# A change to a kernel

A Trainium2 kernel in raw Bass. Each change is traced through the code before it is run; then its result is given, and at the end why.

## The inputs

From the reference program:

~~~python
kernel_name = 'mk_perceiver_d2_seqx_r4_a83f61'
~~~

The reference program's inputs, by name, type and shape:

~~~text
x: float32 [16, 64, 256]
ctx_1024: float32 [16, 1601, 256]
mask_B_ik0: int32 [16]
mask_Bx1xSxS2_fk0: float32 [16, 1, 64, 1601]
L0_xattn_Wq: float32 [256, 256]
L0_xattn_Wk: float32 [256, 256]
L0_xattn_Wv: float32 [256, 256]
L0_xattn_Wo: float32 [256, 256]
L0_attn_time_decay: float32 [256]
L0_attn_time_first: float32 [256]
L0_attn_Wk_t: float32 [256, 256]
L0_attn_Wv_t: float32 [256, 256]
L0_attn_Wr_t: float32 [256, 256]
L0_attn_Wk_c: float32 [1024, 256]
L0_attn_Wv_c: float32 [256, 1024]
L0_attn_Wr_c: float32 [256, 256]
L0_attn_ln1_g: float32 [256]
L0_attn_ln1_b: float32 [256]
L0_attn_ln2_g: float32 [256]
L0_attn_ln2_b: float32 [256]
L0_attn_mix_k: float32 [256]
L0_attn_mix_v: float32 [256]
L0_attn_mix_r: float32 [256]
L0_attn_cmix_k: float32 [256]
L0_attn_cmix_r: float32 [256]
L0_ffn_Wr: float32 [256, 8]
L0_ffn_W1: float32 [8, 256, 1024]
L0_ffn_b1: float32 [8, 1024]
L0_ffn_W2: float32 [8, 1024, 256]
L0_ffn_b2: float32 [8, 256]
L1_xattn_Wq: float32 [256, 256]
L1_xattn_bq: float32 [256]
L1_xattn_Wk: float32 [256, 256]
L1_xattn_bk: float32 [256]
L1_xattn_Wv: float32 [256, 256]
L1_xattn_bv: float32 [256]
L1_xattn_Wo: float32 [256, 256]
L1_xattn_bo: float32 [256]
L1_attn_Wq: float32 [256, 256]
L1_attn_Wk: float32 [256, 128]
L1_attn_Wv: float32 [256, 128]
L1_attn_Wo: float32 [256, 256]
L1_attn_lambda_q1: float32 [8]
L1_attn_lambda_k1: float32 [8]
L1_attn_lambda_q2: float32 [8]
L1_attn_lambda_k2: float32 [8]
L1_attn_rms_w: float32 [16]
L1_ffn_w_router: float32 [256]
L1_ffn_w_block: float32 [256, 256]
~~~

## The kernel

This version passes the check below. Parts that the changes do not touch are left out, as marked.

~~~python
from contextlib import ExitStack
import numpy as np
import concourse.bass as bass
from concourse import mybir
F32 = mybir.dt.float32
F32R = mybir.dt.float32r
ACT = mybir.ActivationFunctionType
ALU = mybir.AluOpType
AX = mybir.AxisListType
P = 128
NB, T, D, KEYS = 16, 64, 256, 1601
TOK = NB * T
NT = TOK // P
HALVES = D // P
BANK = 512
# ... lines 16 to 24 left out
    parts = []
    def put(name, a):
        a = np.asarray(a, np.float32)
        full = np.zeros((P, a.shape[1]), np.float32)
        full[:a.shape[0]] = a
        CONST[name] = (sum(x.shape[1] for x in parts), a.shape[1])
        parts.append(full)
# ... lines 32 to 51 left out
    return np.concatenate(parts, axis=1)
CONSTANTS = shape_constants()
class Chip:
    def __init__(self, nc):
        self.nc, self.used = nc, []
    def sem(self, name):
        self.used.append(self.nc.alloc_semaphore(name))
        return self.used[-1]
# ... lines 60 to 62 left out
        self.used = []
def after(eng, sem, count):
    if not isinstance(count, int) or count > 0:
        eng.wait_ge(sem, count)
def counted(eng, sem):
    at = [0]
    def link(ins):
        at[0] += 1
        ins.then_inc(sem, 1)
        eng.wait_ge(sem, at[0])
    return link
def split_products(nc, out, stat, mov, start, stop):
    (sh, sl), (mh, ml) = stat, mov
    nc.tensor.matmul(out, sh, mh, start=start, stop=False)
    nc.tensor.matmul(out, sh, ml, start=False, stop=False)
    return nc.tensor.matmul(out, sl, mh, start=False, stop=stop)
# ... lines 79 to 81 left out
        block = ctx.enter_context(nc.Block())
        @block.sync
        def _(sp):
            sp.dma_start(chip.x[:, :, :], dram["x"].rearrange("n p c -> p n c")).then_inc(loaded, 16)
            sp.dma_start(chip.const[:, :], dram["constants"]).then_inc(loaded, 16)
            sp.wait_ge(loaded, 32)
def norm_stage(nc, chip, x, y, yT, weights, affine=None, twice=False, more_sync=None, more_pool=None, tag=""):
    with ExitStack() as ctx:
        def sb(name, shape, dt=F32):
            return ctx.enter_context(nc.sbuf_tensor(name + tag, shape, dt))
        def sem(name):
            return chip.sem(name + tag)
# ... lines 94 to 97 left out
        chain, var_ready, std_ready, y_ready = (
            sem("norm_" + n) for n in ("chain", "var_ready", "std_ready", "y_ready"))
        turned, loaded = sem("norm_turned"), sem("norm_loaded")
        block = ctx.enter_context(nc.Block())
        rounds = [(x, y), (y, z)] if twice else [(x, y)]
        @block.sync
        def _(sp):
            for tile, view in weights:
                sp.dma_start(tile, view).then_inc(loaded, 16)
            if more_sync is not None:
                more_sync(sp)
            if weights:
                sp.wait_ge(loaded, 16 * len(weights))
        if more_pool is not None:
            @block.gpsimd
            def _(pool):
                more_pool(pool, loaded)
# ... lines 115 to 158 left out
def chan(w):
    return w.rearrange("(c p) n -> p c n", p=P)
# ... lines 161 to 164 left out
        block = ctx.enter_context(nc.Block())
        @block.sync
        def _(sp):
            cross.load(sp, 0, 2)
            cross.load(sp, 0, 3)
# ... lines 170 to 178 left out
        def _(dve):
            for h in range(HALVES):
                for q in range(2):
                    dve.wait_ge(done, 2 * h + q + 1)
                    nc.vector.tensor_scalar(qT[:, h, BANK * q:BANK * q + BANK], ps[2 * h + q][:, :],
                                            bq[:, h:h + 1], scale, ALU.add, ALU.mult)
        @block.scalar
        def _(act):
            for s in cross.stack:
                for j in range(4):
                    nc.scalar.activation(s[96:P, j, :], chip.cst("one")[96:P, :].to_broadcast([PW, KPAD]), ACT.Copy)
        @block.gpsimd
        def _(pool):
            cross.split(pool, 0, 2)
            cross.split(pool, 0, 3)
class Cross:
    def __init__(self, nc, chip, ctx, ctxT, tag):
        def sb(name, shape, dt=F32):
            return ctx.enter_context(nc.sbuf_tensor(name + tag, shape, dt))
        self.nc, self.ctxT = nc, ctxT
# ... lines 199 to 213 left out
        w, cols = self.width(j), slice(BANK * j, BANK * j + self.width(j))
# ... lines 215 to 250 left out
    RING = 3
# ... lines 252 to 256 left out
        def sb(name, shape, dt=F32):
            return ctx.enter_context(nc.sbuf_tensor(name + tag, shape, dt))
        def sem(name):
            return chip.sem(name + tag)
# ... lines 261 to 266 left out
        parts = sb("max_parts", [P, 4, 4])
# ... lines 268 to 285 left out
        block = ctx.enter_context(nc.Block())
        def even(chunk):
            return cross.width(chunk) + (cross.width(chunk) & 1)
        def rows(tile):
            return min(P, KEYS - P * tile)
# ... lines 291 to 631 left out
        ones = ctx.enter_context(nc.sbuf_tensor("ones" + tag, [1, P], F32))
        block = ctx.enter_context(nc.Block())
# ... lines 634 to 655 left out
def rwkv_stage(nc, chip, dram, tag):
    F = 4 * D
    FC = F // P
    with ExitStack() as ctx:
        def sb(name, shape, dt=F32):
            return ctx.enter_context(nc.sbuf_tensor(name + tag, shape, dt))
        y, shifted = sb("y", [P, NT, D]), sb("shifted", [P, HALVES, NB, T + 1])
        cols = {n: sb(n, [P, HALVES]) for n in ("ln1_g", "ln1_b", "ln2_g", "ln2_b", "time_first")}
# ... lines 664 to 668 left out
            def _(dve):
                nc.vector.memset(shifted[:, :, :, 0:1], 0.0)
# ... lines 671 to 677 left out
        norm_stage(nc, chip, chip.x, y, target, weights, affine=(cols["ln1_g"], cols["ln1_b"]), twice=True, tag=tag)
# ... lines 679 to 684 left out
        now, before = shifted[:, h, :, 1:T + 1], shifted[:, h, :, 0:T]
# ... lines 686 to 688 left out
def time_mix(nc, chip, y, shifted, mixes, first, wt, tag):
    EPS = 1e-8
    with ExitStack() as ctx:
        def sb(name, shape, dt=F32):
            return ctx.enter_context(nc.sbuf_tensor(name + tag, shape, dt))
        def sem(name):
            return chip.sem(name + tag)
        rest = sb("rest", [P, 5, HALVES])
        mixed, part = [sb(f"mixed{i}", [P, HALVES, TOK]) for i in range(3)], sb("part", [P, NB, T])
# ... lines 698 to 703 left out
        chain, mixed_ready, projected, kept = sem("chain"), sem("mixed_ready"), sem("projected"), sem("kept")
# ... lines 705 to 708 left out
        block = ctx.enter_context(nc.Block())
# ... lines 710 to 712 left out
        def _(dve):
# ... lines 714 to 764 left out
            for q in range(NT // 2):
                dve.wait_ge(wkv_turned, q + 1)
                rows = y[:, 2 * q:2 * q + 2, :]
                nc.vector.tensor_tensor(rows, rows, ps[q][:, :].rearrange("p (a c) -> p a c", c=D), ALU.add)
        @block.tensor
        def _(pe):
            for i, n in enumerate(("Wk_t", "Wv_t", "Wr_t")):
                pe.wait_ge(mixed_ready, i + 1)
                for h in range(HALVES):
                    for q in range(2):
                        bank = 4 * (i % 2) + 2 * h + q
# ... lines 776 to 790 left out
        def _(act):
            for i in range(3):
                for h in range(HALVES):
                    for q in range(2):
                        act.wait_ge(projected, 4 * i + 2 * h + q + 1)
                        nc.scalar.activation(kvr[i][:, h, BANK * q:BANK * q + BANK],
                                             ps[4 * (i % 2) + 2 * h + q][:, :],
                                             ACT.Sigmoid if i == 2 else ACT.Copy).then_inc(kept, 1)
            for h in range(HALVES):
                for t, before, f, after in ((e, e_in, ACT.Exp, e_out), (gap, gap_in, ACT.Exp, gap_out),
# ... lines 801 to 804 left out
                    nc.scalar.activation(t[:, :], t[:, :], f).then_inc(after, 1)
def channel_mix(nc, chip, y, shifted, mixes, wrc, wkc, wvc, tag):
    FC = wvc.shape[1]
    with ExitStack() as ctx:
        def sb(name, shape, dt=F32):
            return ctx.enter_context(nc.sbuf_tensor(name + tag, shape, dt))
        def sem(name):
            return chip.sem(name + tag)
        rest, part = sb("crest", [P, 5, HALVES]), sb("cpart", [P, NB, T])
        mixed = [sb(f"cmixed{i}", [P, HALVES, TOK]) for i in range(2)]
        hidden, gate = sb("hidden", [P, FC, TOK]), sb("gate", [P, NT, D])
        pk = [ctx.enter_context(nc.psum_tensor(f"ck{i}{tag}", [P, BANK], F32)) for i in range(4)]
        pv = [ctx.enter_context(nc.psum_tensor(f"cv{i}{tag}", [P, BANK], F32)) for i in range(4)]
        chain, mixed_ready, up, relu, squared = (sem("cchain"), sem("cmixed_ready"), sem("up"), sem("relu"),
                                                 sem("squared"))
        gated, gate_ready, down = sem("gated"), sem("gate_ready"), sem("down")
        block = ctx.enter_context(nc.Block())
        @block.vector
        def _(dve):
# ... lines 824 to 830 left out
            for n in range(NT):
                dve.wait_ge(gate_ready, n // 2 + 1)
                dve.wait_ge(down, 2 * (n // 2) + 2)
# ... lines 834 to 837 left out
        def _(pe):
            pe.wait_ge(mixed_ready, 1)
            for q in range(2):
                for f in range(FC):
# ... lines 842 to 847 left out
                    ins.then_inc(up, 1)
# ... lines 849 to 855 left out
            for n in range(NT):
                if n % 4 == 0:
                    pe.wait_ge(squared, FC * (n // 4 + 1))
                pe.wait_ge(gate_ready, n // 2 + 1)
                for f in range(FC):
                    ins = nc.tensor.matmul(pv[n // 2][:, D * (n % 2):D * (n % 2) + D], hidden[:, f, P * n:P * n + P],
                                           wvc[:, f, :], start=f == 0, stop=f == FC - 1)
                ins.then_inc(down, 1)
        @block.scalar
        def _(act):
            for u in range(2 * FC):
                act.wait_ge(up, u + 1)
                q, f = u // FC, u % FC
                nc.scalar.activation(hidden[:, f, BANK * q:BANK * q + BANK], pk[u % 4][:, :], ACT.Relu).then_inc(relu, 1)
            for i in range(4):
                act.wait_ge(gated, i + 1)
                nc.scalar.activation(gate[:, 2 * i:2 * i + 2, :], pv[i][:, :].rearrange("p (a c) -> p a c", c=D),
                                     ACT.Sigmoid).then_inc(gate_ready, 1)
        @block.gpsimd
        def _(pool):
            for u in range(2 * FC):
# ... lines 877 to 1093 stand in the diff
    with ExitStack() as ctx:
        def sb(name, shape, dt=F32):
            return ctx.enter_context(nc.sbuf_tensor(name + tag, shape, dt))
        def sem(name):
            return chip.sem(name + tag)
        yT, wo = sb("yT", [P, HALVES, TOK]), sb("wo", [P, HALVES, D])
        wq, wk, wv = sb("wq", [P, HALVES, 2 * D]), sb("wk", [P, HALVES, D]), sb("wv", [P, HALVES, P])
        lam, gain = sb("lam", [P, 4, HD]), sb("gain", [P, 2 * HD])
        with nc.sbuf_tensor("y" + tag, [P, NT, D], F32) as y:
            def all_rows(a):
                return a.rearrange("(o d) -> o d", o=1).to_broadcast([P, a.shape[0]])
            weights = [(wq[:, :, :], chan(dram["dWq"])), (wk[:, :, :], chan(dram["dWk"])),
                       (wv[:, :, :], chan(dram["L1_attn_Wv"])), (wo[:, :, :], chan(dram["dWo"])),
                       (gain[:, :], all_rows(dram["L1_attn_rms_w"]))]
            weights += [(lam[:, i, :], all_rows(dram["L1_attn_lambda_" + n])) for i, n in
                        enumerate(("q1", "k1", "q2", "k2"))]
# ... lines 1110 to 1113 left out
        with ExitStack() as c2:
            twice = c2.enter_context(nc.sbuf_tensor("twice" + tag, [P, HALVES, NB, 2, T], F32))
# ... lines 1116 to 1119 left out
            chain, projected, rotated, v_done, lam_in, lam_out, doubled = [
# ... lines 1121 to 1124 left out
            def _(pool):
                for c in range(HALVES):
                    src = yT[:, c, :].rearrange("p (b t) -> p b t", t=T)
                    for a in range(2):
                        nc.gpsimd.tensor_copy(twice[:, c, :, a, :], src).then_inc(doubled, 1)
            @block.tensor
            def _(pe):
                for i in range(3):
                    for q in range(2):
                        for sw in range(2):
                            bank = (4 * i + 2 * q + sw) % 8
# ... lines 1136 to 1153 left out
            def _(dve):
# ... lines 1155 to 1157 left out
                nc.vector.tensor_reduce(ls[:, 0:2], lp[:, :, :], AX.X, ALU.add).then_inc(lam_in, 1)
                for i in range(3):
                    for q in range(2):
                        bank = (4 * i + 2 * q) % 8
# ... lines 1162 to 1179 left out
            def _(act):
                act.wait_ge(lam_in, 1)
                nc.scalar.activation(ls[:, 0:2], ls[:, 0:2], ACT.Exp).then_inc(lam_out, 1)
# ... lines 1183 to 1188 left out
        with ExitStack() as c3:
            sq = c3.enter_context(nc.sbuf_tensor("sq" + tag, [P, NB, P], F32))
            ms = c3.enter_context(nc.sbuf_tensor("ms" + tag, [P, ALL], F32))
            pt = [c3.enter_context(nc.psum_tensor(f"ht{i}{tag}", [P, BANK], F32)) for i in range(4)]
            chain, squared, mean_ready, root, normed, turned = [
# ... lines 1194 to 1208 left out
            def _(dve):
# ... lines 1210 to 1219 left out
                nc.vector.tensor_tensor(groups(heads), groups(heads), gain[:, :].rearrange(
                    "p (o d) -> p o d", o=1).to_broadcast([P, ALL, 2 * HD]), ALU.mult).then_inc(normed, 1)
            @block.tensor
            def _(pe):
                pe.wait_ge(normed, 1)
                for b in range(NB):
                    ins = nc.tensor.transpose(pt[b // 4][:, P * (b % 4):P * (b % 4) + P], heads[:, b, :], chip.ident)
                    if b % 4 == 3:
                        ins.then_inc(turned, 1)
        output_stage(nc, chip, qT, wo, None, None, 0, tag)
def causal_maps(nc, chip, qT, kT, v, heads, unit_weight, tag):
    U, KV, HD = 16, 8, 8
    with ExitStack() as ctx:
        def sb(name, shape, dt=F32):
            return ctx.enter_context(nc.sbuf_tensor(name + tag, shape, dt))
        def sem(name):
            return chip.sem(name + tag)
# ... lines 1237 to 1243 left out
        pt = [ctx.enter_context(nc.psum_tensor(f"dt{i}{tag}", [P, BANK], F32)) for i in range(2)]
        po = [ctx.enter_context(nc.psum_tensor(f"do{i}{tag}", [P, BANK], F32)) for i in range(2)]
        blocks_ready, scored, shifted, exp_done, waits_passed = (sem("blocks_ready"), sem("scored"), sem("shifted"),
# ... lines 1247 to 1249 left out
        block = ctx.enter_context(nc.Block())
        def wide(a):
            return a.rearrange("p (u o) -> p u o", o=1).to_broadcast([P, U, T])
        def bodies(eng, body):
            body(0, 0)
            body(1, 1)
            with eng.Fori(1, NB // 2) as i:
                body(2 * i, 0)
                body(2 * i + 1, 1)
# ... lines 1259 to 1262 left out
            def passed(sem_, count):
                pool.wait_ge(sem_, count)
                pool.sem_inc(waits_passed, 1)
# ... lines 1266 to 1303 left out
            def body(b, par):
                scores(b, par)
                if known(b, 1):
                    values(b - 1, 1 - par)
# ... lines 1308 to 1315 left out
            def body(b, par):
                act.wait_ge(shifted, b + 1)
                nc.scalar.activation(sc[par][:, :, :], sc[par][:, :, :], ACT.Exp).then_inc(exp_done, 1)
                if known(b, 1):
                    move(b - 1, 1 - par)
# ... lines 1321 to 1348 left out
            def body(b, par):
                take(b, par)
                if known(b, 2):
                    keep(b - 2, par)
                if known(b, 1):
                    weigh(b - 1, 1 - par)
# ... lines 1355 to 1358 left out
def depths_stage(nc, chip, dram, tag):
    KEPT = float(int(T * 0.75))
    with ExitStack() as ctx:
        def sb(name, shape, dt=F32):
            return ctx.enter_context(nc.sbuf_tensor(name + tag, shape, dt))
        def sem(name):
            return chip.sem(name + tag)
        y, yT, w, wr = sb("y", [P, NT, D]), sb("yT", [P, HALVES, TOK]), sb("w", [P, HALVES, D]), sb("wr", [P, D])
# ... lines 1367 to 1374 left out
        chain, own_ready, spread, projected, gelus = [sem(n) for n in ("fchain", "own_ready", "spread", "fprojected",
                                                                       "gelus")]
        block = ctx.enter_context(nc.Block())
        def wide(t, n):
            return t[:, :].rearrange("p (n o) -> p n o", o=1).to_broadcast([P, NT, n])
        def table(name):
            return chip.cst(name).rearrange("p (o t) -> p o t", o=1).to_broadcast([P, NT, T])
# ... lines 1382 to 1393 left out
        def _(act):
            for i in range(4):
                act.wait_ge(projected, i + 1)
                nc.scalar.activation(out[:, 2 * i:2 * i + 2, :], pm[i][:, :].rearrange("p (a c) -> p a c", c=D),
                                     ACT.Gelu_apprx_tanh).then_inc(gelus, 1)
        @block.vector
        def _(dve):
# ... lines 1401 to 1404 left out
            nc.vector.tensor_tensor(own[:, :, :], table("own_column"), wide(score, T), ALU.mult).then_inc(own_ready, 1)
# ... lines 1406 to 1423 left out
def cross_stage(nc, chip, dram, layer, tag, mask):
    with ExitStack() as ctx:
        def sb(name, shape, dt=F32):
            return ctx.enter_context(nc.sbuf_tensor(name + tag, shape, dt))
# ... lines 1428 to 1430 left out
        w_step = chip.sem("w_step" + tag)
# ... lines 1432 to 1434 left out
        with ExitStack() as ctx2:
            split = [[ctx2.enter_context(nc.sbuf_tensor(n + tag, [P, HALVES, D], F32R))
                      for n in (w + "_hi", w + "_lo")] for w in ("wk", "wv")]
            with ExitStack() as ctx3:
                y, yT, wq, wk, wv = [ctx3.enter_context(nc.sbuf_tensor(n + tag, [P, *s], F32)) for n, s in
# ... lines 1440 to 1449 left out
                def early_splits(pool, loaded):
# ... lines 1451 to 1456 left out
                    for i, (w, (hi, lo)) in enumerate(zip((wk, wv), split)):
                        nc.gpsimd.tensor_copy(hi[:, :, :], w[:, :, :]).then_inc(w_step, 1)
                        pool.wait_ge(w_step, i + 1)
# ... lines 1460 to 1462 left out
                norm_stage(nc, chip, chip.x, y, lambda h, q: yT[:, h, BANK * q:BANK * q + BANK], weights,
                           more_sync=early_loads, more_pool=early_splits, tag=tag)
# ... lines 1465 to 1470 left out
        block = ctx.enter_context(nc.Block())
        @block.sync
        def _(sp):
            sp.dma_start(out.rearrange("n p c -> p n c"), chip.x[:, :, :]).then_inc(stored, 16)
            sp.wait_ge(stored, 16)
STAGES = "ABCDEF"
def build(nc, dram, out):
    with ExitStack() as ctx:
        chip = Chip(nc)
        chip.x = ctx.enter_context(nc.sbuf_tensor("x", [P, NT, D], F32))
        chip.const = ctx.enter_context(nc.sbuf_tensor("const", list(CONSTANTS.shape), F32))
        chip.cst = lambda name: chip.const[:, CONST[name][0]:CONST[name][0] + CONST[name][1]]
        chip.ident = chip.cst("ident")
# ... lines 1484 to 1488 left out
            rwkv_stage(nc, chip, dram, "_b")
            chip.end_stage()
        if "C" in STAGES:
            experts_stage(nc, chip, dram, "_c")
            chip.end_stage()
        if "D" in STAGES:
            cross_stage(nc, chip, dram, "L1_xattn_", "_d", dram["mask"])
            chip.end_stage()
        if "E" in STAGES:
            differential_stage(nc, chip, dram, "_e")
            chip.end_stage()
        if "F" in STAGES:
            depths_stage(nc, chip, dram, "_f")
        store(nc, chip, out)
COLUMNS = ["L0_attn_" + n for n in ("ln1_g", "ln1_b", "ln2_g", "ln2_b", "time_first", "mix_k", "mix_v", "mix_r",
# ... lines 1504 to 1510 stand in the diff
            o[k] = v
    for k in ("Wk_t", "Wv_t", "Wr_t", "Wk_c", "Wv_c", "Wr_c"):
        o["L0_attn_" + k] = a["L0_attn_" + k].T
    for k in ("Wq", "Wk", "Wv", "Wo"):
        o["L1_xattn_" + k] = a["L1_xattn_" + k].T
    for n in COLUMNS:
        o[n] = a[n].reshape(HALVES, P).T
    o["L0_ffn_b1"] = a["L0_ffn_b1"].reshape(8, 8, P).transpose(0, 2, 1)
    wq = a["L1_attn_Wq"].reshape(D, 8, 2, 2, 8).transpose(0, 2, 1, 3, 4)
    wk = a["L1_attn_Wk"].reshape(D, 8, 2, 8)
    swap = [4, 5, 6, 7, 0, 1, 2, 3]
    o["dWq"] = np.concatenate([wq.reshape(D, D), wq[..., swap].reshape(D, D)], axis=1)
    o["dWk"] = np.concatenate([wk.reshape(D, P), wk[..., swap].reshape(D, P)], axis=1)
    o["dWo"] = a["L1_attn_Wo"].reshape(8, 2, 16, D).transpose(1, 0, 2, 3).reshape(D, D)
    return {k: np.ascontiguousarray(v) for k, v in o.items()}
def kernel(**inputs):
# ... lines 1527 to 1530 left out
    dram = {k: nc.dram_tensor("in_" + k, v.shape, mybir.dt.from_np(v.dtype), kind="ExternalInput").ap()
# ... lines 1532 to 1535 left out
~~~

## The check

Each version is built for the chip and then run in the instruction-level simulator with its race detector on. The run must end, and the outputs must be finite and agree with the reference within bounds. A version can fail by a data race, a semaphore race, a deadlock, NaN or inf, wrong values, a read of memory that it has not written, or a refusal by the build. The simulator fills memory that was never written with NaN and refuses most reads of bytes that still belong to an earlier tile. The race detector takes semaphore waits and drains, with what follows from them, as order. Queue order serves between TensorE's matmuls and transposes, except in the row-tile case below; on another engine it does not order a compute instruction's write after an earlier compute instruction's read, whatever the distance. It also counts as data races, when nothing orders them, two engines on one PSUM bank and 32-partition quadrant, reads included; two matmuls from different row tiles of one tiling mode into one bank and quadrant; and two Pool instructions in which different Q7 cores both read or both write the same 16 partitions, the cores being counted from each operand's start partition. A wait on an engine's compute instruction covers its earlier compute instructions. Most reads of SBUF or PSUM bytes last written under another tensor's name are refused, padding included.

## Change 1, to the kernel above

~~~diff
--- before.py
+++ after.py
@@ -877,217 +877,310 @@
                 pool.wait_ge(relu, u + 1)
                 t = hidden[:, u % FC, BANK * (u // FC):BANK * (u // FC) + BANK]
                 nc.gpsimd.tensor_tensor(t, t, t, ALU.mult).then_inc(squared, 1)
+SLOTS, E, F = 15, 8, 1024
+FC = F // P
+TABLE = {}
+def dispatch_tables():
+    r = np.arange(P)
+    parts = []
+    def put(name, a):
+        a = np.asarray(a, np.float32) * np.ones((P, 1), np.float32)
+        TABLE[name] = (sum(x.shape[1] for x in parts), a.shape[1])
+        parts.append(a)
+    put("below", r[:, None] < r[None, :])
+    put("ones", np.ones((1, P)))
+    put("steps", [[128.0 * k for k in range(E)]])
+    put("lower", [[float(k < e) for e in range(E) for k in range(E)]])
+    put("slot", [[float(s) for s in range(SLOTS)]])
+    put("expert", [[float(e) for e in range(E)]])
+    put("place", [[float(c) for c in range(BANK)]])
+    put("chunk", [[float(BANK * k) for k in range(4)]])
+    put("own_place", 128.0 * np.arange(SLOTS)[None, :] + r[:, None])
+    return np.concatenate(parts, axis=1)
+TABLES = dispatch_tables()
 def experts_stage(nc, chip, dram, tag):
-    E, F = 8, 1024
-    FC = F // P
     w1_d, w2_d, b1_d = dram["L0_ffn_W1"], dram["L0_ffn_W2"], dram["L0_ffn_b1"]
     with ExitStack() as ctx:
         def sb(name, shape, dt=F32):
             return ctx.enter_context(nc.sbuf_tensor(name + tag, shape, dt))
         def sem(name):
             return chip.sem(name + tag)
-        yh, yl = sb("y_hi", [P, HALVES, TOK], F32R), sb("y_lo", [P, HALVES, TOK], F32R)
-        gate, b2 = sb("gate", [P, NT, E]), sb("b2", [E, D])
-        w1r, w2r = sb("w1_raw", [P, HALVES, F]), sb("w2_raw", [P, FC, D])
-        b1 = [sb(f"b1_{i}", [P, FC]) for i in range(2)]
-        w1 = [[sb(f"w1_{n}{i}", [P, HALVES, F], F32R) for n in ("hi", "lo")] for i in range(2)]
-        with ExitStack() as ctx2:
-            y, yT, wr = [ctx2.enter_context(nc.sbuf_tensor(n + tag, [P, *s], F32)) for n, s in
-                         (("y", [NT, D]), ("yT", [HALVES, TOK]), ("wr", [HALVES, E]))]
-            norm_stage(nc, chip, chip.x, y, lambda h, q: yT[:, h, BANK * q:BANK * q + BANK],
-                       [(wr[:, :, :], chan(dram["L0_ffn_Wr"])), (b2[:, :], dram["L0_ffn_b2"])], tag=tag)
-            route(nc, chip, yT, yh, yl, wr, gate, b2, tag)
-        w2 = [[sb(f"w2_{n}{i}", [P, FC, D], F32R) for n in ("hi", "lo")] for i in range(2)]
-        g = [sb(f"g{i}", [P, BANK]) for i in range(2)]
-        gh = [sb(f"g_hi{i}", [P, FC, BANK], F32R) for i in range(2)]
-        gl = [sb(f"g_lo{i}", [P, FC, BANK], F32R) for i in range(2)]
-        hid = [ctx.enter_context(nc.psum_tensor(f"hid{i}{tag}", [P, BANK], F32)) for i in range(4)]
-        out = [ctx.enter_context(nc.psum_tensor(f"eo{i}{tag}", [P, BANK], F32)) for i in range(4)]
-        w1_in, w2_in, w_step, w1_ready, w2_ready, b1_in, waits_passed = (
-            sem("w1_in"), sem("w2_in"), sem("w_step"), sem("w1_ready"), sem("w2_ready"), [sem("b1_in0"), sem("b1_in1")],
-            sem("waits_passed"))
-        hid_done, gelu_done, g_hi_done, g_ready = sem("hid_done"), sem("gelu_done"), sem("g_hi_done"), sem("g_ready")
-        out_done, added = sem("out_done"), sem("added")
-        block = ctx.enter_context(nc.Block())
-        def bodies(eng, body):
-            body(0, 0)
-            with eng.Fori(0, E // 2 - 1) as i:
-                body(2 * i + 1, 1)
-                body(2 * i + 2, 0)
-            body(E - 1, 1)
-        @block.sync
-        def _(sp):
-            def body(e, par):
-                after(sp, w1_ready, e)
-                sp.dma_start(w1r[:, :, :], w1_d[bass.ds(e, 1), :, :].rearrange("a (c p) n -> p (a c) n", p=P)
-                             ).then_inc(w1_in, 16)
-                after(sp, gelu_done, 16 * (e - 1))
-                sp.dma_start(b1[par][:, :], b1_d[bass.ds(e, 1), :, :].rearrange("a p f -> p (a f)")
-                             ).then_inc(b1_in[par], 16)
-                after(sp, w2_ready, e)
-                sp.dma_start(w2r[:, :, :], w2_d[bass.ds(e, 1), :, :].rearrange("a (f p) n -> p (a f) n", p=P)
-                             ).then_inc(w2_in, 16)
-            bodies(sp, body)
-        @block.gpsimd
-        def _(pool):
-            def passed(sem_, count):
-                pool.wait_ge(sem_, count)
-                pool.sem_inc(waits_passed, 1)
-            def body(e, par):
-                passed(w1_in, 16 * e + 16)
-                if not isinstance(e, int) or e >= 2:
-                    passed(hid_done, 16 * (e - 1))
-                nc.gpsimd.tensor_copy(w1[par][0][:, :, :], w1r[:, :, :]).then_inc(w_step, 1)
-                passed(w_step, 2 * e + 1)
-                nc.gpsimd.tensor_tensor(w1[par][1][:, :, :], w1r[:, :, :], w1[par][0][:, :, :].bitcast(F32),
-                                        ALU.subtract).then_inc(w1_ready, 1)
-                passed(w2_in, 16 * e + 16)
-                if not isinstance(e, int) or e >= 2:
-                    passed(out_done, 8 * (e - 1))
-                nc.gpsimd.tensor_copy(w2[par][0][:, :, :], w2r[:, :, :]).then_inc(w_step, 1)
-                passed(w_step, 2 * e + 2)
-                nc.gpsimd.tensor_tensor(w2[par][1][:, :, :], w2r[:, :, :], w2[par][0][:, :, :].bitcast(F32),
-                                        ALU.subtract).then_inc(w2_ready, 1)
-            bodies(pool, body)
-        @block.tensor
-        def _(pe):
-            def up(e, par, part):
-                pe.wait_ge(w1_ready, e + 1)
-                for f in range(FC):
-                    u = 16 * e + FC * part + f
-                    after(pe, gelu_done, u - 3)
-                    for c in range(HALVES):
-                        cols, toks = slice(P * f, P * f + P), slice(BANK * part, BANK * part + BANK)
-                        ins = split_products(nc, hid[f % 4][:, :], (w1[par][0][:, c, cols], w1[par][1][:, c, cols]),
-                                             (yh[:, c, toks], yl[:, c, toks]), c == 0, c == 1)
-                    ins.then_inc(hid_done, 1)
-            def down(e, par, part):
-                pe.wait_ge(w2_ready, e + 1)
-                pe.wait_ge(g_ready, 16 * e + FC * part + FC)
-                for t in range(4):
-                    k = 2 * e + part
-                    pe.wait_ge(added, 4 * k + t + 1)
-                    for f in range(FC):
-                        cols = slice(P * t, P * t + P)
-                        ins = split_products(nc, out[t][:, D * part:D * part + D],
-                                             (gh[part][:, f, cols], gl[part][:, f, cols]),
-                                             (w2[par][0][:, f, :], w2[par][1][:, f, :]), f == 0, f == FC - 1)
-                    ins.then_inc(out_done, 1)
-            def body(e, par):
-                up(e, par, 0)
-                if not (isinstance(e, int) and e == 0):
-                    down(e - 1, 1 - par, 1)
-                up(e, par, 1)
-                down(e, par, 0)
-            bodies(pe, body)
-            down(E - 1, 1, 1)
-        @block.scalar
-        def _(act):
-            def body(e, par):
-                act.wait_ge(b1_in[par], 8 * (e - par) + 16)
-                for part in range(2):
-                    for f in range(FC):
-                        u = 16 * e + FC * part + f
-                        act.wait_ge(hid_done, u + 1)
-                        after(act, g_ready, u - 1)
-                        nc.scalar.activation(g[f % 2][:, :], hid[f % 4][:, :], ACT.Gelu,
-                                             bias=b1[par][:, f:f + 1]).then_inc(gelu_done, 1)
-            bodies(act, body)
-        @block.vector
-        def _(dve):
-            dve.sem_inc(added, 4)
-            def add(e, part):
-                for t in range(4):
-                    k = 2 * e + part
-                    tile = chip.x[:, 4 * part + t, :]
-                    dve.wait_ge(out_done, 4 * k + t + 1)
-                    nc.vector.scalar_tensor_tensor(tile, out[t][:, D * part:D * part + D],
-                                                   gate[:, 4 * part + t, bass.ds(e, 1)], tile, ALU.mult,
-                                                   ALU.add).then_inc(added, 1)
-            def body(e, par):
-                for part in range(2):
-                    for f in range(FC):
-                        u = 16 * e + FC * part + f
-                        dve.wait_ge(gelu_done, u + 1)
-                        nc.vector.tensor_copy(gh[part][:, f, :], g[f % 2][:, :]).then_inc(g_hi_done, 1)
-                        dve.wait_ge(g_hi_done, u + 1)
-                        nc.vector.tensor_tensor(gl[part][:, f, :], g[f % 2][:, :], gh[part][:, f, :].bitcast(F32),
-                                                ALU.subtract).then_inc(g_ready, 1)
-                    if part:
-                        add(e, 0)
-                    elif not (isinstance(e, int) and e == 0):
-                        add(e - 1, 1)
-            bodies(dve, body)
-            add(E - 1, 1)
-def route(nc, chip, yT, yh, yl, wr, gate, b2, tag):
-    E = 8
+        y, yT, wr = sb("y", [P, NT, D]), sb("yT", [P, HALVES, TOK]), sb("wr", [P, HALVES, E])
+        tables, b1, b2 = sb("tables", [P, TABLES.shape[1]]), sb("b1", [P, E, FC]), sb("b2", [E, D])
+        w2, w2_in = sb("w2", [P, E * FC, D]), sem("w2_in")
+        def load_w2(sp):
+            for e in range(E):
+                sp.dma_start(w2[:, FC * e:FC * e + FC, :],
+                             w2_d[e:e + 1, :, :].rearrange("a (f p) n -> p (a f) n", p=P)).then_inc(w2_in, 16)
+        norm_stage(nc, chip, chip.x, y, lambda h, q: yT[:, h, BANK * q:BANK * q + BANK],
+                   [(wr[:, :, :], chan(dram["L0_ffn_Wr"])), (tables[:, :], dram["dispatch_tables"]),
+                    (b2[:, :], dram["L0_ffn_b2"]), (b1[:, :, :], b1_d.rearrange("e p f -> p e f"))],
+                   more_sync=load_w2, tag=tag)
+        dispatched_experts(nc, chip, y, yT, wr, tables, b1, b2, w1_d, w2, w2_in, tag)
+def dispatched_experts(nc, chip, y, yT, wr, tables, b1, b2, w1_d, w2, w2_in, tag):
+    CHUNKS, RING = 4, 3
     with ExitStack() as ctx:
         def sb(name, shape, dt=F32):
             return ctx.enter_context(nc.sbuf_tensor(name + tag, shape, dt))
         def sem(name):
             return chip.sem(name + tag)
-        logits, key, col = sb("logits", [P, NT, E]), sb("key", [P, NT, E]), [sb(f"col{i}", [P, NT]) for i in range(3)]
-        gT = sb("gT", [E, NT, P])
-        pl = ctx.enter_context(nc.psum_tensor("pl" + tag, [P, BANK], F32))
-        pt = [ctx.enter_context(nc.psum_tensor(f"pt{i}{tag}", [P, BANK], F32)) for i in range(2)]
-        pb = [ctx.enter_context(nc.psum_tensor(f"pb{i}{tag}", [P, BANK], F32)) for i in range(4)]
-        chain, logits_done, shifted_l, exps, gate_ready, gate_turned, gate_kept, bias_done, hi_done = [
-            sem(n) for n in ("rchain", "logits_done", "shifted_l", "exps", "gate_ready", "gate_turned", "gate_kept",
-                             "bias_done", "hi_done")]
+        yh, yl = sb("y_hi", [P, NT, D], F32R), sb("y_lo", [P, NT, D], F32R)
+        lg, key, tmp = sb("logits", [P, NT, E]), sb("key", [P, NT, E]), sb("tmp", [P, NT, E])
+        top, best, total, pmax, pos = [sb(n, [P, NT]) for n in ("top", "best", "total", "pmax", "pos")]
+        used, first, before_chunk = sb("used", [P, E]), sb("first", [P, E]), sb("pos_in_chunk", [P, CHUNKS, NT])
+        upto, which, which_int = sb("upto", [P, SLOTS, E]), sb("which", [P, SLOTS]), sb("which_int", [P, SLOTS], mybir.dt.int32)
+        b1_wide, b1_slot = sb("b1_wide", [P, SLOTS, FC * E]), sb("b1_slot", [P, SLOTS, FC])
+        keyT, diag, posT = sb("keyT", [E, NT, P]), sb("diag", [P, NT, P]), sb("posT", [P, TOK])
+        perm = [sb(f"perm{i}", [P, NT // 2, BANK], F32R) for i in range(2)]
+        permT = [sb(f"permT{i}", [P, TOK], F32R) for i in range(2)]
+        ysT = sb("sortedT", [P, HALVES, SLOTS * P])
+        w1 = [sb(f"w1_{i}", [P, HALVES, F]) for i in range(RING)]
+        g = [sb(f"g{i}", [P, FC, P]) for i in range(2)]
+        o = [[sb(f"o_{n}{i}", [P, D], F32R) for n in ("hi", "lo")] for i in range(2)]
+        misc = ctx.enter_context(nc.psum_tensor("misc" + tag, [P, BANK], F32))
+        hid = [ctx.enter_context(nc.psum_tensor(f"hid{i}{tag}", [P, BANK], F32)) for i in range(2)]
+        out = ctx.enter_context(nc.psum_tensor("eo" + tag, [P, D], F32))
+        comb = [ctx.enter_context(nc.psum_tensor(f"comb{i}{tag}", [P, BANK], F32)) for i in range(4)]
+        chain, hi_done, y_split = sem("chain"), sem("hi_done"), sem("y_split")
+        logits_done, shifted, exps, key_ready, counted_all = (
+            sem(n) for n in ("logits_done", "shifted", "exps", "key_ready", "counted_all"))
+        slots_ready, b1_ready, perm_ready, perm_used = (
+            sem(n) for n in ("slots_ready", "b1_ready", "perm_ready", "perm_used"))
+        key_turned, key_kept, diag_ready, pos_spread, pos_kept = (
+            sem(n) for n in ("key_turned", "key_kept", "diag_ready", "pos_spread", "pos_kept"))
+        sorted_done, sorted_kept = sem("sorted_done"), sem("sorted_kept")
+        w1_in = [sem(f"w1_in{i}") for i in range(RING)]
+        up_done, gelu_done, down_done, o_hi_done, o_ready = (
+            sem(n) for n in ("up_done", "gelu_done", "down_done", "o_hi_done", "o_ready"))
+        permT_ready, combined, added = sem("permT_ready"), sem("combined"), sem("added")
         block = ctx.enter_context(nc.Block())
-        def wide(t):
-            return t[:, :].rearrange("p (n o) -> p n o", o=1).to_broadcast([P, NT, E])
+        def table(name):
+            return tables[:, TABLE[name][0]:TABLE[name][0] + TABLE[name][1]]
+        def wide(t, n):
+            return t.rearrange("p (n o) -> p n o", o=1).to_broadcast([P, t.shape[1], n])
+        def rows(t, n):
+            return t.rearrange("p (o c) -> p o c", o=1).to_broadcast([P, n, t.shape[1]])
+        def places(k):
+            return min(BANK, SLOTS * P - BANK * k)
+        logits_bank, counts = misc[:, 0:NT * E], misc[:, NT * E:NT * E + (NT + 1) * E]
+        counts3 = counts.rearrange("p (n e) -> p n e", e=E)
+        @block.sync
+        def _(sp):
+            sp.wait_ge(slots_ready, 1)
+            for s in range(SLOTS):
+                e = sp.value_load(which_int[0:1, s:s + 1], min_val=0, max_val=E - 1)
+                after(sp, up_done, 8 * (s - RING) + 8)
+                sp.dma_start(w1[s % RING][:, :, :], w1_d[bass.ds(e, 1), :, :].rearrange("a (c p) n -> p (a c) n", p=P)
+                             ).then_inc(w1_in[s % RING], 16)
         @block.gpsimd
         def _(pool):
-            nc.gpsimd.tensor_copy(yh[:, :, :], yT[:, :, :]).then_inc(hi_done, 1)
+            nc.gpsimd.tensor_copy(yh[:, :, :], y[:, :, :]).then_inc(hi_done, 1)
             pool.wait_ge(hi_done, 1)
-            nc.gpsimd.tensor_tensor(yl[:, :, :], yT[:, :, :], yh[:, :, :].bitcast(F32), ALU.subtract)
+            nc.gpsimd.tensor_tensor(yl[:, :, :], y[:, :, :], yh[:, :, :].bitcast(F32), ALU.subtract).then_inc(y_split, 1)
         @block.tensor
         def _(pe):
+            def dispatch(k):
+                w = places(k)
+                for piece in range(2):
+                    pe.wait_ge(perm_ready, 2 * k + piece + 1)
+                    if k >= 2 and piece == 0:
+                        pe.wait_ge(sorted_kept, 2 * (k - 2) + 2)
+                    for c in range(HALVES):
+                        for i in range(NT // 2):
+                            n, bank = NT // 2 * piece + i, comb[2 * (k % 2) + c]
+                            nc.tensor.matmul(bank[:, 0:w], yh[:, n, P * c:P * c + P], perm[piece][:, i, 0:w],
+                                             start=n == 0, stop=False)
+                            ins = nc.tensor.matmul(bank[:, 0:w], yl[:, n, P * c:P * c + P], perm[piece][:, i, 0:w],
+                                                   start=False, stop=n == NT - 1)
+                        if piece == 1:
+                            ins.then_inc(sorted_done, 1)
+                        elif c == 1:
+                            ins.then_inc(perm_used, 1)
+            def up(s):
+                pe.wait_ge(w1_in[s % RING], 16 * (s // RING) + 16)
+                if s % 4 == 0:
+                    pe.wait_ge(sorted_kept, 2 * (s // 4) + 2)
+                for f in range(FC):
+                    if f % 4 == 0:
+                        after(pe, gelu_done, FC * (s - 1) + f + 4)
+                    for c in range(HALVES):
+                        ins = nc.tensor.matmul(hid[f // 4][:, P * (f % 4):P * (f % 4) + P],
+                                               w1[s % RING][:, c, P * f:P * f + P], ysT[:, c, P * s:P * s + P],
+                                               start=c == 0, stop=c == 1)
+                    ins.then_inc(up_done, 1)
+            def down(s, e):
+                pe.wait_ge(gelu_done, FC * s + FC)
+                after(pe, o_ready, s)
+                for f in range(FC):
+                    ins = nc.tensor.matmul(out[:, :], g[s % 2][:, f, :],
+                                           w2[:, bass.ds(e * FC + f, 1), :].rearrange("p a n -> p (a n)"),
+                                           start=f == 0, stop=f == FC - 1)
+                ins.then_inc(down_done, 1)
+            def combine(s):
+                pe.wait_ge(permT_ready, s + 1)
+                pe.wait_ge(o_ready, s + 1)
+                for n in range(NT):
+                    bank = comb[n // 2][:, D * (n % 2):D * (n % 2) + D]
+                    nc.tensor.matmul(bank, permT[s % 2][:, P * n:P * n + P], o[s % 2][0][:, :], start=False, stop=False,
+                                     skip_group_check=True)
+                    ins = nc.tensor.matmul(bank, permT[s % 2][:, P * n:P * n + P], o[s % 2][1][:, :], start=False,
+                                           stop=s == SLOTS - 1, skip_group_check=True)
+                    if s == SLOTS - 1 or n == NT - 1:
+                        ins.then_inc(combined, 1)
             for n in range(NT):
                 for c in range(HALVES):
-                    ins = nc.tensor.matmul(pl[:, E * n:E * n + E], yT[:, c, P * n:P * n + P], wr[:, c, :],
+                    ins = nc.tensor.matmul(logits_bank[:, E * n:E * n + E], yT[:, c, P * n:P * n + P], wr[:, c, :],
                                            start=c == 0, stop=c == 1)
             ins.then_inc(logits_done, 1)
-            pe.wait_ge(gate_ready, 1)
+            pe.wait_ge(key_ready, 1)
+            nc.tensor.matmul(counts[:, 0:NT * E], table("below"), key[:, :, :].rearrange("p n e -> p (n e)"),
+                             start=True, stop=False, skip_group_check=True)
             for n in range(NT):
-                ins = nc.tensor.transpose(pt[n // 4][0:E, P * (n % 4):P * (n % 4) + P], gate[:, n, :], chip.ident)
-            ins.then_inc(gate_turned, 1)
-            pe.wait_ge(gate_kept, 2)
+                left = NT - n
+                ins = nc.tensor.matmul(counts3[:, n + 1:NT + 1, :], table("ones"),
+                                       key[:, n:n + 1, :].to_broadcast([P, left, E]), start=False, stop=n == NT - 1,
+                                       skip_group_check=True)
+            ins.then_inc(counted_all, 1)
             for n in range(NT):
-                ins = nc.tensor.matmul(pb[n // 2][:, D * (n % 2):D * (n % 2) + D], gT[:, n, :], b2[:, :],
-                                       start=True, stop=True)
-            ins.then_inc(bias_done, 1)
+                ins = nc.tensor.transpose(hid[n // 4][0:E, P * (n % 4):P * (n % 4) + P], key[:, n, :], chip.ident)
+            ins.then_inc(key_turned, 1)
+            pe.wait_ge(slots_ready, 1)
+            expert = [pe.value_load(which_int[0:1, s:s + 1], min_val=0, max_val=E - 1) for s in range(SLOTS)]
+            pe.wait_ge(y_split, 1)
+            dispatch(0)
+            dispatch(1)
+            pe.wait_ge(diag_ready, 1)
+            pe.wait_ge(key_kept, 2)
+            for i in range(2):
+                ins = nc.tensor.matmul(hid[i][:, :], table("ones"),
+                                       diag[:, 4 * i:4 * i + 4, :].rearrange("p n c -> p (n c)"), start=True, stop=True)
+            ins.then_inc(pos_spread, 1)
+            dispatch(2)
+            dispatch(3)
+            pe.wait_ge(pos_kept, 2)
+            up(0)
+            pe.wait_ge(sorted_kept, 2 * CHUNKS)
+            for n in range(NT):
+                nc.tensor.matmul(comb[n // 2][:, D * (n % 2):D * (n % 2) + D], keyT[:, n, :], b2[:, :],
+                                 start=n % 2 == 0, stop=False, skip_group_check=True)
+            pe.wait_ge(w2_in, 16 * E)
+            for s in range(SLOTS):
+                if s + 1 < SLOTS:
+                    up(s + 1)
+                if s:
+                    combine(s - 1)
+                down(s, expert[s])
+            combine(SLOTS - 1)
         @block.scalar
         def _(act):
-            act.wait_ge(shifted_l, 1)
-            nc.scalar.activation(logits[:, :, :], logits[:, :, :], ACT.Exp).then_inc(exps, 1)
+            def keep_sorted(k):
+                for c in range(HALVES):
+                    act.wait_ge(sorted_done, 2 * k + c + 1)
+                    nc.scalar.activation(ysT[:, c, BANK * k:BANK * k + places(k)], comb[2 * (k % 2) + c][:, 0:places(k)],
+                                         ACT.Copy).then_inc(sorted_kept, 1)
+            def gelu(s):
+                for f in range(FC):
+                    if f % 4 == 0:
+                        act.wait_ge(up_done, FC * s + f + 4)
+                    if f == 0:
+                        after(act, down_done, s - 1)
+                    nc.scalar.activation(g[s % 2][:, f, :], hid[f // 4][:, P * (f % 4):P * (f % 4) + P], ACT.Gelu,
+                                         bias=b1_slot[:, s, f:f + 1]).then_inc(gelu_done, 1)
+            def keep_hi(s):
+                act.wait_ge(down_done, s + 1)
+                after(act, combined, s - 1)
+                nc.scalar.activation(o[s % 2][0][:, :], out[:, :], ACT.Copy).then_inc(o_hi_done, 1)
+            act.wait_ge(shifted, 1)
+            nc.scalar.activation(lg[:, :, :], lg[:, :, :], ACT.Exp).then_inc(exps, 1)
+            act.wait_ge(key_turned, 1)
+            for i in range(2):
+                nc.scalar.activation(keyT[:, 4 * i:4 * i + 4, :], hid[i][0:E, :].rearrange("p (n c) -> p n c", c=P),
+                                     ACT.Copy).then_inc(key_kept, 1)
+            keep_sorted(0)
+            keep_sorted(1)
+            act.wait_ge(pos_spread, 1)
+            for i in range(2):
+                nc.scalar.activation(posT[:, BANK * i:BANK * i + BANK], hid[i][:, :], ACT.Copy).then_inc(pos_kept, 1)
+            keep_sorted(2)
+            keep_sorted(3)
+            act.wait_ge(b1_ready, 1)
+            for s in range(SLOTS):
+                gelu(s)
+                if s:
+                    keep_hi(s - 1)
+            keep_hi(SLOTS - 1)
         @block.vector
         def _(dve):
             link = counted(dve, chain)
+            def permutation(k):
+                w = places(k)
+                for piece in range(2):
+                    if k:
+                        dve.wait_ge(perm_used, k) if piece == 0 else dve.wait_ge(sorted_done, 2 * k)
+                    half = before_chunk[:, k, NT // 2 * piece:NT // 2 * piece + NT // 2]
+                    nc.vector.tensor_tensor(perm[piece][:, :, 0:w], rows(table("place")[:, 0:w], NT // 2), wide(half, w),
+                                            ALU.is_equal).then_inc(perm_ready, 1)
+            def back(s):
+                after(dve, combined, s - 1)
+                nc.vector.tensor_scalar(permT[s % 2][:, :], posT[:, :], table("own_place")[:, s:s + 1], None,
+                                        ALU.is_equal).then_inc(permT_ready, 1)
+            def keep_lo(s):
+                dve.wait_ge(o_hi_done, s + 1)
+                nc.vector.tensor_tensor(o[s % 2][1][:, :], out[:, :], o[s % 2][0][:, :].bitcast(F32),
+                                        ALU.subtract).then_inc(o_ready, 1)
             dve.wait_ge(logits_done, 1)
-            link(nc.vector.tensor_copy(logits[:, :, :], pl[:, 0:NT * E].rearrange("p (n e) -> p n e", e=E)))
-            link(nc.vector.tensor_reduce(col[0][:, :], logits[:, :, :], AX.X, ALU.max))
-            nc.vector.tensor_tensor(logits[:, :, :], logits[:, :, :], wide(col[0]), ALU.subtract).then_inc(shifted_l, 1)
+            link(nc.vector.tensor_copy(lg[:, :, :], logits_bank.rearrange("p (n e) -> p n e", e=E)))
+            link(nc.vector.tensor_reduce(top[:, :], lg[:, :, :], AX.X, ALU.max))
+            nc.vector.tensor_tensor(lg[:, :, :], lg[:, :, :], wide(top[:, :], E), ALU.subtract).then_inc(shifted, 1)
             dve.wait_ge(exps, 1)
-            link(nc.vector.tensor_reduce(col[0][:, :], logits[:, :, :], AX.X, ALU.max))
-            link(nc.vector.tensor_reduce(col[1][:, :], logits[:, :, :], AX.X, ALU.add))
-            link(nc.vector.reciprocal(col[1][:, :], col[1][:, :]))
-            link(nc.vector.tensor_tensor(col[1][:, :], col[0][:, :], col[1][:, :], ALU.mult))
-            link(nc.vector.tensor_tensor(key[:, :, :], logits[:, :, :], wide(col[0]), ALU.is_equal))
+            link(nc.vector.tensor_reduce(top[:, :], lg[:, :, :], AX.X, ALU.max))
+            link(nc.vector.tensor_tensor(key[:, :, :], lg[:, :, :], wide(top[:, :], E), ALU.is_equal))
             link(nc.vector.tensor_tensor(key[:, :, :], key[:, :, :], chip.cst("expert_order").rearrange(
                 "p (o e) -> p o e", o=1).to_broadcast([P, NT, E]), ALU.mult))
-            link(nc.vector.tensor_reduce(col[2][:, :], key[:, :, :], AX.X, ALU.max))
-            link(nc.vector.tensor_tensor(key[:, :, :], key[:, :, :], wide(col[2]), ALU.is_equal))
-            nc.vector.tensor_tensor(gate[:, :, :], key[:, :, :], wide(col[1]), ALU.mult).then_inc(gate_ready, 1)
-            dve.wait_ge(gate_turned, 1)
-            for i in range(2):
-                nc.vector.tensor_copy(gT[:, 4 * i:4 * i + 4, :], pt[i][0:E, :].rearrange("p (a c) -> p a c", c=P)
-                                      ).then_inc(gate_kept, 1)
-            dve.wait_ge(bias_done, 1)
-            for i in range(4):
-                rows = chip.x[:, 2 * i:2 * i + 2, :]
-                nc.vector.tensor_tensor(rows, rows, pb[i][:, :].rearrange("p (a c) -> p a c", c=D), ALU.add)
+            link(nc.vector.tensor_reduce(best[:, :], key[:, :, :], AX.X, ALU.max))
+            nc.vector.tensor_tensor(key[:, :, :], key[:, :, :], wide(best[:, :], E), ALU.is_equal).then_inc(key_ready, 1)
+            link(nc.vector.tensor_reduce(total[:, :], lg[:, :, :], AX.X, ALU.add))
+            link(nc.vector.reciprocal(total[:, :], total[:, :]))
+            nc.vector.tensor_tensor(pmax[:, :], top[:, :], total[:, :], ALU.mult)
+            dve.wait_ge(counted_all, 1)
+            link(nc.vector.tensor_tensor(tmp[:, :, :], wide(counts3[:, NT, :], E), rows(table("steps"), E), ALU.is_gt))
+            link(nc.vector.tensor_reduce(used[:, :], tmp[:, :, :], AX.X, ALU.add))
+            link(nc.vector.tensor_tensor(tmp[:, :, :], rows(used[:, :], E),
+                                         table("lower").rearrange("p (e k) -> p e k", k=E), ALU.mult))
+            link(nc.vector.tensor_reduce(first[:, :], tmp[:, :, :], AX.X, ALU.add))
+            link(nc.vector.scalar_tensor_tensor(tmp[:, :, :], rows(first[:, :], NT), 128.0, counts3[:, 0:NT, :],
+                                                ALU.mult, ALU.add))
+            link(nc.vector.tensor_tensor(tmp[:, :, :], tmp[:, :, :], key[:, :, :], ALU.mult))
+            link(nc.vector.tensor_reduce(pos[:, :], tmp[:, :, :], AX.X, ALU.add))
+            link(nc.vector.tensor_tensor(upto[:, :, :], rows(first[:, :], SLOTS), wide(table("slot"), E), ALU.is_le))
+            link(nc.vector.tensor_reduce(which[:, :], upto[:, :, :], AX.X, ALU.add))
+            link(nc.vector.tensor_scalar(which[:, :], which[:, :], -1.0, None, ALU.add))
+            nc.vector.tensor_copy(which_int[:, :], which[:, :]).then_inc(slots_ready, 1)
+            link(nc.vector.tensor_tensor(before_chunk[:, :, :], rows(pos[:, :], CHUNKS), wide(table("chunk"), NT),
+                                         ALU.subtract))
+            permutation(0)
+            permutation(1)
+            nc.vector.tensor_tensor(diag[:, :, :], rows(chip.ident, NT), wide(pos[:, :], P), ALU.mult).then_inc(diag_ready, 1)
+            permutation(2)
+            permutation(3)
+            link(nc.vector.tensor_tensor(upto[:, :, :], rows(table("expert"), SLOTS), wide(which[:, :], E), ALU.is_equal))
+            link(nc.vector.tensor_tensor(
+                b1_wide[:, :, :].rearrange("p s (f e) -> p s f e", e=E),
+                upto[:, :, :].rearrange("p s (f e) -> p s f e", f=1).to_broadcast([P, SLOTS, FC, E]),
+                b1[:, :, :].rearrange("p e (s f) -> p s f e", s=1).to_broadcast([P, SLOTS, FC, E]), ALU.mult))
+            nc.vector.tensor_reduce(b1_slot[:, :, :].rearrange("p s f -> p (s f)"),
+                                    b1_wide[:, :, :].rearrange("p s (f e) -> p (s f) e", e=E), AX.X,
+                                    ALU.add).then_inc(b1_ready, 1)
+            dve.wait_ge(pos_kept, 2)
+            back(0)
+            for s in range(SLOTS):
+                if s + 1 < SLOTS:
+                    back(s + 1)
+                keep_lo(s)
+            for n in range(NT):
+                dve.wait_ge(combined, SLOTS + n // 2 * 2 + 1)
+                nc.vector.scalar_tensor_tensor(chip.x[:, n, :], comb[n // 2][:, D * (n % 2):D * (n % 2) + D],
+                                               pmax[:, n:n + 1], chip.x[:, n, :], ALU.mult, ALU.add)
 def differential_stage(nc, chip, dram, tag):
     U, S, KV, HD = 16, T, 8, 8
     LAMBDA_INIT = 0.8 - 0.6 * float(np.exp(-0.3 * 12))
@@ -1504,7 +1597,7 @@
                                      "cmix_k", "cmix_r")] + ["L1_xattn_" + n for n in ("bq", "bk", "bv")]
 def laid_out(inputs):
     a = {k: np.asarray(v) for k, v in inputs.items()}
-    o = {"x": a["x"].reshape(NT, P, D), "constants": CONSTANTS, "ctxT": a["ctx_1024"].transpose(0, 2, 1),
+    o = {"x": a["x"].reshape(NT, P, D), "constants": CONSTANTS, "dispatch_tables": TABLES, "ctxT": a["ctx_1024"].transpose(0, 2, 1),
          "mask": a["mask_Bx1xSxS2_fk0"].reshape(NB, T, KEYS)}
     for k, v in a.items():
         if k.startswith(("L0_", "L1_")):
~~~

### Trace

1. The hunks, in order.
- New module names SLOTS=15, E=8, F=1024, FC=8 and `TABLES`, which is [128, 882].
- `experts_stage` now keeps y, yT, wr, tables, b1, b2 and w2 [P,64,256] resident, with w2 loaded under `w2_in` through `more_sync`.
- `route` and the dense expert loop go. `dispatched_experts` sorts tokens into 15 slots of 128. PSUM: misc, hid×2, out [P,256], comb×4. About 30 semaphores; w1 ring of 3.
- `laid_out` gains "dispatch_tables".

2. Tables. Widths are 128+128+8+64+15+8+512+4+15 = 882, float32 throughout (`np.ones((P, 1), np.float32)`). The dictionary entry reaches DRAM under the name that the stage loads. The arithmetic is consistent.

3. Space, in bytes per partition.
- x, y, yT: 24576. wr, tables, b1, b2: 64+3528+256+1024 = 4872. w2: 65536. Running total 94984.
- yh, yl 16384; lg, key, tmp and the other small tiles 1720; b1_wide, b1_slot 4320; keyT, diag, posT 12288; perm 16384; permT 8192; ysT 15360; w1 24576; g 8192; o 4096. These add 111512.
- The total is 206496, plus `const`. Its full width is in omitted lines; the printed names (ident, one, expert_order, own_column) are narrow. This stays a tight margin, not a finding.

4. PSUM. misc 2048, hid 4096, out 1024, comb 8192: at most eight banks even if `out` is padded. Could an unpadded `out` make comb[0] straddle a bank? The printed lines do not show the allocator's alignment, so this remains a builder risk.

5. Routing on DVE. Does the second reduce into `top` overwrite it while the subtract still reads it? `act.wait_ge(shifted, 1)`, then `dve.wait_ge(exps, 1)`, orders it. The key steps are linked; PE waits `key_ready` before reading key. pmax equals max/sum, the old col[1].

6. Counts. The logits in misc are copied out by a linked DVE op before `key_ready`, so PE may restart that bank. `below` with start=True clears the bank's bits and writes columns n=0..7 of counts3. The n=0 ones matmul adds to columns 1..7 and overwrites column 8, whose bit is clear; n=7 adds only to column 8. DVE touches misc again only after `counted_all`. `skip_group_check` covers the overlap.

7. Slots. used = number of k with count > 128k, which is ceil(count/128). At most 8+7 = 15 slots are needed, equal to SLOTS. `which` is the largest e with first[e] ≤ s: an empty expert shares its start with the next, so it is passed over. Slots past the total get the last expert, with zero rows and no matching position. Indices stay 0..7, and w2's dynamic index reaches at most 63 of 64.

8. Register loads. SP and PE wait `slots_ready` before reading which_int. PE keeps 15 values alive and forms `e * FC + f` 120 times. Whether registers run out is not shown by the lines; nothing printed refutes it either way.

9. Permutation and dispatch.
- k=0: no waits; perm_ready becomes 1, 2. Dispatch(0) increments `perm_used` once (piece 0, c=1) and `sorted_done` twice.
- k=1: piece 0 waits perm_used 1, piece 1 waits sorted_done 2: each buffer's last reads are done.
- k=2 uses comb[0], comb[1] again and waits sorted_kept 2, Act's two copies of k=0. k=3: w=1920-1536=384, waits 4.
- yh/yl are written before `y_split`; yl's increment also follows `hi_done`. y itself now supplies the stationary operand, token-major, which yields [D chunk, place]. This matches ysT.

10. hid reuse. Key transposes fill partitions 0..7 and Act copies to keyT. PE waits `key_kept` 2 before spreading positions, then `pos_kept` 2 before up(0). diag is read after `diag_ready`. posT sums one nonzero integer per column, so it is exact.

11. Is b1_slot legal and right? b1_wide's inputs have three free dimensions, (s,f,e), with steps of zero where broadcast. That fits the 3-D pattern the skill names for the two-tensor form if the partition is counted apart, as the skill's separate channel count indicates. Rows select b1[p,e,f]; Act waits `b1_ready`.

12. Main loop.
- up(1): f=0 waits gelu_done 4, f=4 waits 8. Act's f=0 waits up_done 8s+4, so PE is finished with that bank before Act reads it.
- s=1: up(2), then combine(0) needs o_ready 1. Act does gelu(1) (up_done 16, already met), then keep_hi(0); DVE has done back(1) and keep_lo(0). down(1) needs o_ready 1. No cycle.
- s=7: back(8) waits combined 7, meaning combine(6), issued in this same PE trip before down(7). keep_lo(7) follows keep_hi(7), which follows gelu(8), whose up(8) is already issued.
- s=14: combine(13) needs keep_hi(13), after gelu(14), which needs up(14) from s=13 and down_done 13. All are earlier.

13. Write-after-read in the rings. g[s%2]: Act waits down_done s-1. o hi: combined s-1. o lo: keep_lo itself has only `o_hi_done`, but Act's wait on combined precedes it, so the order is transitive. permT: combined s-1. The `out` bank: PE waits o_ready s, and DVE reads after Act. w1: SP waits up_done 8(s-3)+8; each ring slot has its own semaphore, so the waits of 16 per turn are full counts. w2_in is awaited at the full 128.

14. comb accumulation. PE waits sorted_kept 8 before the bias. start is set on even n only, so odd halves find clear bits and overwrite; every combine then adds. K=8 bias and K=128 combine are not two row tiles of one tiling mode, and TensorE writes land in issue order.

15. End. combined is 14 after s=13; combine(14) adds 8. n=0 waits 16 (both halves of bank 0 done), n=7 waits 22 = 14+8. DVE therefore reads a bank only after PE has left it. x gets pmax·(b2 + expert), the original formula.

16. Weighing. No race, stuck wait or wrong index was found. The riskiest access is keep_lo's overwrite of o lo, closed by `after(act, combined, s - 1)` ahead of `o_hi_done`. What remains are build limits: the SBUF margin, alignment of `out`, and PE registers. A pass is the likelier forecast, with a build refusal as the runner-up.

Verdict before the run: it passes the check (chance of passing: 71 in 100).

### Result

The version passed the check. It also gave the right result on a Trainium2 chip.

## Why change 1 passed

A near version failed with a data race:

~~~text
PsumBankConflict: PSUM bank conflict (core 0): Activation READ(hid0_c) and the earlier PE WRITE(hid0_c) both use PSUM bank 1, partitions 0-31, and nothing orders them: the earlier instruction is PE instruction #8027 and engine Activation is only synchronized with PE instructions through #8021.
Prior Instruction I-17181 :  PE Matmult out=[dt.float32@hid0_c_set+384:[[512, 128], [1, 128]]] in=[dt.float32@sortedT_c_set+1920:[[3840, 128], [1, 128]], dt.float32@w1_0_c_set+1408:[[2048, 128], [1, 128]]] start_tensor_calc=False stop_tensor_calc=True tile_size=(128, 128) tile_position=(0, 0)  update:S[up_done_c]++1
[cut]
~~~

From that version to this one (the hunks that bear on the fault; 5 others are left out):

~~~diff
--- before.py
+++ after.py
@@ -1002,5 +1002,6 @@
                     pe.wait_ge(sorted_kept, 2 * (s // 4) + 2)
                 for f in range(FC):
-                    after(pe, gelu_done, FC * (s - 1) + f + 1)
+                    if f % 4 == 0:
+                        after(pe, gelu_done, FC * (s - 1) + f + 4)
                     for c in range(HALVES):
                         ins = nc.tensor.matmul(hid[f // 4][:, P * (f % 4):P * (f % 4) + P],
@@ -1080,5 +1081,6 @@
             def gelu(s):
                 for f in range(FC):
-                    act.wait_ge(up_done, FC * s + f + 1)
+                    if f % 4 == 0:
+                        act.wait_ge(up_done, FC * s + f + 4)
                     if f == 0:
                         after(act, down_done, s - 1)
~~~

The easiest place to break is the sharing of a PSUM bank between TensorE and another engine. Each `hid[f // 4]` holds four 128-column blocks in one bank, so a wait per block is too weak: Activation would read block f while PE writes block f+1 of the same bank.

The near version did that with `act.wait_ge(up_done, FC * s + f + 1)`. Its message names an Activation read of hid0 beside a PE write at `hid0_c_set+384`, the bank's fourth block, with Activation synchronized only through an earlier PE instruction.

Here `act.wait_ge(up_done, FC * s + f + 4)` at f = 0 and 4 waits for all four blocks, and `after(pe, gelu_done, FC * (s - 1) + f + 4)` holds PE off until all four have been read.

Two more places in this version follow the same rule. `out` is one [P, D] tile guarded by `after(pe, o_ready, s)`. The final wait is `SLOTS + n // 2 * 2 + 1`, which covers both halves of a `comb` bank. The cut message shows only the `hid` conflict, and the hunks left out are not printed, so the near run says nothing of these two.

The rule, one bank and 32-partition quadrant for one engine at a time, stands in the check and in the Trainium skill's PSUM page.

The trace in hindsight. The forecast was right. Step 12 decided it: up_done 8s+4 before Act's read, gelu_done 4 and 8 before PE's next write. Step 15 closed the `comb` banks with waits of 16 to 22, which recount correctly, and step 13 closed `out`.

Step 13's "Act's wait on combined precedes it" holds wherever it is needed: for s below 2 `after` emits no wait, but there o lo is first written, so nothing is overwritten.

The pass settles step 3's SBUF margin (`const` rested on left-out lines), step 4's doubt on an unpadded `out` making comb[0] straddle a bank, step 8's registers, and step 11's operand shape for the build. Step 16 chose the o lo overwrite as riskiest; the near run points to the `hid` banks, which step 12 had closed.

To carry over. When several blocks of one PSUM bank pass between TensorE and another engine, check that the waits in both directions count the whole bank, not the single block being read or written.
